# A change to a kernel

A Trainium2 kernel in raw Bass. Each change is traced through the code before it is run; then its result is given, and at the end why.

## The inputs

From the reference program:

~~~python
kernel_name = 'mk_prb_d1_jaxref_r8_8cc22e'
~~~

The reference program's inputs, by name, type and shape:

~~~text
L0_attn_x: float32 [32, 256, 128]
L0_attn_Wq: float32 [128, 128]
L0_attn_Wk: float32 [128, 128]
L0_attn_Wv: float32 [128, 256]
L0_attn_Wg: float32 [128, 256]
L0_attn_Wgk: float32 [128, 4]
L0_attn_bgk: float32 [4]
L0_attn_Wo: float32 [256, 128]
L0_attn_gnorm_w: float32 [64]
L0_ffn_gate_w: float32 [128, 8]
L0_ffn_w1: float32 [8, 128, 512]
L0_ffn_b1: float32 [8, 512]
L0_ffn_w2: float32 [8, 512, 128]
L0_ffn_b2: float32 [8, 128]
~~~

## The kernel

This version passes the check below. Parts that the changes do not touch are left out, as marked.

~~~python
from contextlib import ExitStack
import concourse.bass as bass
from concourse import mybir
ALU = mybir.AluOpType
ACT = mybir.ActivationFunctionType
AX = mybir.AxisListType
F32 = mybir.dt.float32
BF16 = mybir.dt.bfloat16
I32 = mybir.dt.int32
F32R = mybir.dt.float32r
P = 128
LN_EPS = 1e-5
RMS_EPS = 1e-5
GATE_NORM = 16.0
def turn(i, j, d, n):
    return i + (j + d) // n, (j + d) % n
def inside(i, j, d, n):
    return not isinstance(i, int) or 0 <= i * 2 + j + d < n
class Chain:
    def __init__(self, eng, sem, per_step):
        self.eng, self.sem, self.per_step = eng, sem, per_step
    def begin(self, step):
        self.base, self.n = step * self.per_step, 0
    def up(self, ins):
        ins.then_inc(self.sem, 1)
        self.n += 1
    def wait(self):
        self.eng.wait_ge(self.sem, self.base + self.n)
    def end(self):
        assert self.n == self.per_step
def build_layer(nc, x, Wq, Wk, Wv, Wg, Wgk, bgk, Wo, gnorm_w, gate_w, w1, b1, w2, b2, out):
    SEQS, SEQ, D = x.shape
    TOKENS = SEQS * SEQ
    TILES = TOKENS // P
    H = Wgk.shape[1]
    DK = Wq.shape[1] // H
    DV = Wv.shape[1] // H
    HV = H * DV
    EXP, _, FF = w1.shape
# ... lines 40 to 45 left out
    HT = TILES // 2
# ... lines 47 to 49 left out
    BLOCKS = TILES + EXP - 1
    TURNS = -(-BLOCKS // R)
    TAIL = BLOCKS - (TURNS - 1) * R
    ROWS = TURNS * R
    XW = D + 4
# ... lines 55 to 57 left out
    TE = TILES * EXP
    TH = TILES * H
    KC = TE // P
    BAND = (2 * KC - 1) * P
# ... lines 62 to 64 left out
    sorted_dram = nc.dram_tensor("sorted_rows", [ROWS * P, XW], F32).ap()
    gc_dram = nc.dram_tensor("decay_rows", [TH, P], F32).ap()
    eq_dram = nc.dram_tensor("decay_exp_rows", [TH, P], F32).ap()
    with ExitStack() as ctx:
        def sb(name, shape, dt=F32):
            return ctx.enter_context(nc.sbuf_tensor(name, shape, dt))
        def ps(name, shape):
            return ctx.enter_context(nc.psum_tensor(name, shape, F32))
        def sem(name):
            return ctx.enter_context(nc.semaphore(name))
# ... lines 75 to 80 left out
        before = sb("before", [P, P], BF16)
        onesb = sb("onesb", [P, P], BF16)
        band_i = sb("band_i", [P, BAND], I32)
        band = sb("band", [P, BAND], BF16)
        iota_i = sb("iota_i", [P, P], I32)
        iota_f = sb("iota_f", [P, P])
        ids = sb("ids", [P, TILES], I32)
# ... lines 88 to 91 left out
        headmask = sb("headmask", [P, HV])
# ... lines 93 to 106 left out
        xT_all = sb("xT_all", [P, SEQS, SEQ])
        w2_sb = xT_all[:, 0:EXP * FC * D // SEQ, :].rearrange("p s n -> p (s n)").rearrange("p (e c d) -> p e c d", c=FC, d=D)
        x_all = sb("x_all", [P, TILES, XW])
        stats = sb("stats", [P, TILES, 6])
        msum = sb("msum", [P, TILES])
        mdif = sb("mdif", [P, TILES])
        msq = sb("msq", [P, TILES])
        vpe = sb("vpe", [P, TILES])
        rstd = x_all[:, :, D + 2]
        lg = sb("lg", [P, TILES, NL])
        lmax = sb("lmax", [P, TILES])
        d_all = sb("d_all", [P, TILES, EXP])
        ex = sb("ex", [P, TILES, EXP])
# ... lines 120 to 128 left out
        e_k = sb("e_k", [P, TILES, H])
        gcT = sb("gcT", [P, 2, P])
        eqT = sb("eqT", [P, 2, P])
        val = sb("val", [P, TILES, EXP])
# ... lines 133 to 143 stand in the diff
        blank = sb("blank", [P, BR, XW])
        isge = sb("isge", [P, BLOCKS, EXP - 1])
        be_f = sb("be_f", [P, BLOCKS])
        be = sb("be", [P, BLOCKS], I32)
        x_hi = [sb(f"x_hi{j}", [P, SEQ], F32R) for j in range(2)]
# ... lines 149 to 153 left out
        qe = [sb(f"qe{j}", [P, P]) for j in range(2)]
        qk_sb = sb("qk_sb", [P, 2 * SEQ])
        kT = qk_sb[:, SEQ:2 * SEQ]
        v_sb = [sb(f"v_sb{j}", [P, 2, HV]) for j in range(2)]
        th = sb("th", [P, 2, HV])
        gate = [sb(f"gate{j}", [P, 2, HV]) for j in range(2)]
        kd = sb("kd", [P, H * DK])
        S_sb = sb("S_sb", [P, HV])
        pr = sb("pr", [P, 2, H * P])
# ... lines 163 to 167 left out
        on = sb("on", [P, 2, HV])
# ... lines 169 to 180 left out
        psKS = ps("psKS", [P, 512])
        psA = ps("psA", [P, 2, 512])
        psO = ps("psO", [P, 512])
        psT = ps("psT", [P, 512])
# ... lines 185 to 198 left out
        pool_consts = sem("pool_consts")
        dve_stats = sem("dve_stats")
        rstd_ready = sem("rstd_ready")
# ... lines 202 to 214 left out
        dve_route = sem("dve_route")
        act_decay = sem("act_decay")
        pe_decay = sem("pe_decay")
        ex_ready = sem("ex_ready")
        count_ready = sem("count_ready")
# ... lines 220 to 225 stand in the diff
        first_band = sem("first_band")
        band_made = sem("band_made")
        dve_late = sem("dve_late")
        wo_scaled = sem("wo_scaled")
        sort_cleared = sem("sort_cleared")
        placed = sem("placed")
# ... lines 232 to 238 left out
        s_ready = sem("s_ready")
        o_ready = sem("o_ready")
# ... lines 241 to 251 left out
        p_ready = sem("p_ready")
# ... lines 253 to 255 left out
        s_copied = sem("s_copied")
# ... lines 257 to 260 left out
        tick = sem("tick")
# ... lines 262 to 270 left out
        STATS_N = HT + 5
# ... lines 272 to 280 left out
        def _(sp):
# ... lines 282 to 320 left out
            def step(i, j):
                s = i * 2 + j
                if inside(i, j, 2, SEQS):
                    sp.wait_ge(qe_ready, s + 1)
                    load_eq(i + 1, j)
                if inside(i, j, -3, SEQS):
                    store_res(*turn(i, j, -3, 2))
                if inside(i, j, 2, SEQS):
                    sp.wait_ge(e_ready, s + 1)
                    load_gc(i + 1, j)
# ... lines 331 to 386 left out
        def _(pool):
            c = [0]
            def const(ins):
                ins.then_inc(pool_consts, 1)
                c[0] += 1
# ... lines 392 to 394 left out
            nc.gpsimd.affine_select(out=ident[:], in_=ident[:], pattern=[[1, P]], compare_op=ALU.is_equal,
                                    fill=0.0, base=0, channel_multiplier=-1).then_inc(first_consts, 1)
            nc.gpsimd.memset(centre[:], 1.0 - 1.0 / D).then_inc(first_consts, 1)
            pool.wait_ge(first_consts, 4)
            nc.gpsimd.affine_select(out=centre[:], in_=centre[:], pattern=[[1, P]], compare_op=ALU.is_equal,
                                    fill=-1.0 / D, base=0, channel_multiplier=-1).then_inc(first_consts, 1)
# ... lines 401 to 404 left out
            nc.gpsimd.memset(blank[:, :, D + 1:D + 2], float(TOKENS)).then_inc(blank_made, 1)
            const(nc.gpsimd.iota(band_i[:], pattern=[[1, BAND]], base=-(KC - 1) * P + BAND, channel_multiplier=-1))
            const(nc.gpsimd.memset(upto[:], 1.0 / GATE_NORM))
            const(nc.gpsimd.memset(sixteenth[:], 1.0 / GATE_NORM))
            const(nc.gpsimd.memset(neg_half_ident[:], -0.5))
            const(nc.gpsimd.memset(before[:], 1.0))
# ... lines 411 to 418 stand in the diff
            const(nc.gpsimd.affine_select(out=neg_half_ident[:], in_=neg_half_ident[:], pattern=[[1, P]], compare_op=ALU.is_equal,
# ... lines 420 to 425 stand in the diff
                const(nc.gpsimd.memset(qmask[h * DK:(h + 1) * DK, h % 2:h % 2 + 1], 1.0))
            pool.wait_ge(pool_consts, c[0])
# ... lines 428 to 434 stand in the diff
                pool.wait_ge(first_band, 1)
                nc.gpsimd.affine_select(out=band[:], in_=band[:], pattern=[[1, BAND]], compare_op=ALU.is_ge,
                                        fill=0.0, base=-(KC - 1) * P - 1, channel_multiplier=-1).then_inc(band_made, 1)
            def mask_dec(i, j):
                s = i * 2 + j
                pool.wait_ge(e_ready, s + 1)
                pool.sem_inc(tick, 1)
                nc.gpsimd.affine_select(out=E[j][:], in_=E[j][:], pattern=[[0, 2 * H], [1, P]], compare_op=ALU.is_ge,
                                        fill=0.0, base=0, channel_multiplier=-1).then_inc(e_masked, 1)
            def rms_step(i, j):
# ... lines 445 to 476 stand in the diff
                b = i * R + j
                pool.wait_ge(dve_y, (b + 1) * Y_N)
                pool.wait_ge(sidx_ready, b + 1)
                pool.sem_inc(tick, 1)
                nc.gpsimd.indirect_dma_start(out=out_rows, out_offset=bass.IndirectOffsetOnAxis(ap=sidx[j][:], axis=0),
                                             in_=yw[j][:], in_offset=None, bounds_check=TOKENS - 1, oob_is_err=False,
                                             compute_op=ALU.add).then_inc(scattered[j], 16)
# ... lines 484 to 495 left out
        def _(pe):
# ... lines 497 to 536 left out
            def decay_sums(a):
                pe.wait_ge(dve_route, ROUTE[f"g{a}"])
# ... lines 539 to 543 left out
                nc.tensor.matmul(psT[:, 0:P], lnv[:].rearrange("p t h -> p (t h)"), neg_half_ident[:], start=False, stop=True).then_inc(pe_decay, 1)
# ... lines 545 to 549 left out
            def transpose_b1():
                pe.wait_ge(small_loaded, SMALL * 16)
                pe.wait_ge(lg_copied, 2)
                nc.tensor.transpose(psT[:, 3 * P:3 * P + EXP * FC], b1_rows[:], ident[0:EXP * FC, 0:EXP * FC]).then_inc(b1_ps_ready, 1)
            oh = onehot[:].rearrange("p t e -> p (t e)")
            def count_tokens():
                pe.wait_ge(dve_route, ROUTE["onehot"])
                for a in range(KC):
                    last = nc.tensor.matmul(psT[:, 2 * P + a:2 * P + a + 1], oh[:, a * P:(a + 1) * P], onesb[:, 0:1], start=True, stop=True)
                last.then_inc(count_ready, 1)
            def count_totals():
# ... lines 561 to 576 stand in the diff
                pe.wait_ge(lo_ready, s + 1)
                parts = [(x_hi[j], w_hi), (x_hi[j], w_lo), (x_lo[j], w_hi)]
                if not (isinstance(i, int) and s == 0):
# ... lines 580 to 588 left out
            def proj_vg(i, j):
                s = i * 2 + j
                parts = [(x_hi[j], w_hi), (x_hi[j], w_lo), (x_lo[j], w_hi)]
                if not (isinstance(i, int) and s == 0):
# ... lines 593 to 595 left out
                    if not (isinstance(i, int) and s - 1 in BY_HALVES):
                        pe.wait_ge(p_ready, (s - 1) * 2 + 1)
# ... lines 598 to 601 left out
            def first_keys(i, j):
                s = i * 2 + j
                pe.wait_ge(qk_copied, s + 1)
                nc.tensor.transpose(psKS[:, 0:P], kT[:, 0:P], ident[:]).then_inc(k0_ready, 1)
            def scores(i, j):
# ... lines 607 to 612 stand in the diff
                        last = nc.tensor.matmul(ps_pair[h // 2][:, h % 2, k * P:(k + 1) * P], kT[rows_h, k * P:(k + 1) * P], qk_sb[rows_h, k * P:(k + 1) * P],
                                                start=True, stop=True)
                        if k == 1 and h % 2 == 1:
                            last.then_inc(a_ready, 1)
            def scores_by_halves(i, j):
                s = i * 2 + j
                if not (isinstance(i, int) and s == 0):
                    pe.wait_ge(p_ready, s * 2)
# ... lines 621 to 626 left out
                            last.then_inc(a_ready, 1)
            def state(i, j):
# ... lines 629 to 635 stand in the diff
                    pe.wait_ge(p_ready, (s + 1) * 2)
# ... lines 637 to 657 stand in the diff
                if not (isinstance(i, int) and s == 0):
                    pe.wait_ge(res_ready, s)
# ... lines 660 to 663 left out
            def project_out(i, j):
                s = i * 2 + j
                pe.wait_ge(oT_copied, s + 1)
                for k in range(2):
                    for a in range(2):
# ... lines 669 to 675 stand in the diff
                state(i, j)
                project_out(*turn(i, j, -2, 2))
# ... lines 678 to 683 stand in the diff
            pe.wait_ge(first_consts, 3)
            for a in range(8):
                nc.tensor.matmul(psT[:, 0:P], ident[:], ident[:], start=True, stop=True)
# ... lines 687 to 705 left out
            pe.wait_ge(pool_consts, POOL_CONSTS)
# ... lines 707 to 719 left out
            pe.wait_ge(dve_route, ROUTE["gdiff0"])
# ... lines 721 to 738 left out
            pe.wait_ge(dve_route, ROUTE["gdiff1"])
            transpose_on(0, 0)
# ... lines 741 to 748 stand in the diff
            last = SEQS // 2 - 1
            step(last, 0)
            psXT = [psQK, psKS]
            psY = [psA[:, 0, :], psA[:, 1, :]]
# ... lines 753 to 768 left out
            def layer2(i, j, e):
                b = i * R + j
                pe.wait_ge(gelu_done, b + 1)
                if isinstance(i, int) and b < 2:
                    pe.wait_ge(p_ready, SEQS * 2)
# ... lines 774 to 782 left out
            def block_step(i, j, back=True):
# ... lines 784 to 786 left out
                if not (isinstance(i, int) and i * R + j + 1 >= BLOCKS):
# ... lines 788 to 794 stand in the diff
            pe.wait_ge(qe_ready, SEQS)
# ... lines 796 to 819 left out
        def _(act):
# ... lines 821 to 846 left out
            def copy_lg(S):
                act.wait_ge(lg_ps_ready, S + 1)
                n = GT * GT
                nc.scalar.copy(lg[:, S * n:(S + 1) * n, :].rearrange("p (g k) n -> p g k n", k=GT),
                               psT[:].rearrange("p (k g n) -> p g k n", g=GT, n=LS)[:, :, :, 0:NL]).then_inc(lg_copied, 1)
            def log_var(a):
                act.wait_ge(dve_stats, (a + 1) * STATS_N)
                nc.scalar.activation(lnv[:], vpe[:, a * HT:(a + 1) * HT].unsqueeze(2).to_broadcast([P, HT, H]), ACT.Ln).then_inc(act_decay, 1)
            def inv_std(a):
                act.wait_ge(act_decay, a * DECAY_N + 1)
                nc.scalar.activation(rstd[:, a * HT:(a + 1) * HT], lnv[:, :, 0], ACT.Exp, scale=-0.5).then_inc(rstd_ready, 1)
            def log_gate(a):
                act.wait_ge(dve_route, ROUTE[f"az{a}"])
# ... lines 860 to 862 left out
            def decay_rows(a):
                act.wait_ge(pe_decay, [1, 4][a])
                nc.scalar.copy(gcT[:, a, :], psT[:, 0:P]).then_inc(act_decay, 1)
            def decay_exps(a):
                nc.scalar.activation(eqT[:, a, :], psT[:, 0:P], ACT.Exp).then_inc(act_decay, 1)
            def decay_keys(a):
                act.wait_ge(dve_route, ROUTE[f"gdiff{a}"])
                nc.scalar.activation(e_k[:, a * HT:(a + 1) * HT, :].rearrange("p t h -> p (t h)"), gdiff[:, a * HC:(a + 1) * HC], ACT.Exp).then_inc(act_decay, 1)
            def copy_b1():
# ... lines 872 to 878 stand in the diff
                s = i * 2 + j
                act.wait_ge(qk_ready, s + 1)
                if not (isinstance(i, int) and s == 0):
                    act.wait_ge(k0_ready, s)
                    act.wait_ge(a_ready, s * 2)
                if isinstance(i, int) and s in BY_HALVES:
                    for b in range(2):
                        nc.scalar.activation(qb[:, b, :], psQK[:, 0:SEQ], ACT.Identity, scale=qmask[:, b:b + 1])
                    nc.scalar.copy(kT, psQK[:, SEQ:2 * SEQ]).then_inc(qk_copied, 1)
# ... lines 888 to 898 left out
            def copy_v(i, j):
# ... lines 900 to 903 left out
                nc.scalar.copy(v_sb[j][:], psVG[:, :, 0:HV]).then_inc(v_copied, 1)
            def exp_dec(i, j):
                s = i * 2 + j
                act.wait_ge(gcB_loaded[j], (i + 1) * 16)
                if not (isinstance(i, int) and s < 2):
                    act.wait_ge(p_ready, (s - 1) * 2)
# ... lines 910 to 914 left out
            def square(i, j):
                s = i * 2 + j
                act.wait_ge(o_ready, s + 1)
                if not (isinstance(i, int) and s == 0):
                    act.wait_ge(dve_ms, (s - 1) * MS_N + 1)
                nc.scalar.activation(sq[:].rearrange("p k n -> p (k n)"), psO[:], ACT.Square).then_inc(sq_ready, 1)
            def copy_oT(i, j):
                s = i * 2 + j
                act.wait_ge(oT_ps_ready, s + 1)
                if not (isinstance(i, int) and s == 0):
                    act.wait_ge(wo_ready, s)
                nc.scalar.copy(oT[:].rearrange("p a t -> p (a t)"), psT[:]).then_inc(oT_copied, 1)
# ... lines 927 to 935 stand in the diff
                    copy_oT(*turn(i, j, -2, 2))
# ... lines 937 to 942 stand in the diff
            pad_wr()
            act.wait_ge(xT_copied, 1)
            split_hi(0, 0)
# ... lines 946 to 986 left out
            act.wait_ge(rstd_ready, 2)
# ... lines 988 to 994 left out
            split_hi(1, 1)
            copy_qk(1, 0)
            decay_keys(1)
# ... lines 998 to 1006 stand in the diff
            last = SEQS // 2 - 1
            for j in range(2):
                step(last, j)
            psXT = [psQK, psKS]
# ... lines 1011 to 1016 left out
            def gelu(i, j):
# ... lines 1018 to 1021 left out
                if isinstance(i, int) and b < 2:
                    act.wait_ge(*[(o_ready, SEQS - 1), (gate_ready, SEQS)][b])
# ... lines 1024 to 1050 left out
        def _(dve):
# ... lines 1052 to 1057 left out
            def variances(a):
                half = slice(a * HT, (a + 1) * HT)
# ... lines 1060 to 1074 left out
            def then(ins, name=None):
                c.up(ins)
                if name:
                    assert ROUTE[name] == c.n, (name, c.n)
                c.wait()
            def bc(ap, shape):
                return ap.to_broadcast(shape)
# ... lines 1082 to 1089 left out
            def decay_logits(a):
                half = slice(a * HT, (a + 1) * HT)
                dve.wait_ge(lg_copied, 2 * a + 2)
                dve.wait_ge(rstd_ready, a + 1)
# ... lines 1094 to 1106 left out
            def router_logits(a):
# ... lines 1108 to 1110 left out
                then(nc.vector.tensor_tensor(d, l, bc(m.unsqueeze(2), [P, HT, EXP]), ALU.subtract))
            def choose(a):
                t = a * HT
                v, m = val[:, t:t + HT, :], vmax[:, t:t + HT]
# ... lines 1115 to 1123 stand in the diff
                dve.wait_ge(band_step, 1)
# ... lines 1125 to 1177 stand in the diff
                s = i * 2 + j
                c_ms.begin(s)
                dve.wait_ge(sq_ready, s + 1)
                c_ms.up(nc.vector.tensor_reduce(ms[:], sq[:].rearrange("p k (h d) -> p (k h) d", d=DV), AX.X, ALU.add))
# ... lines 1182 to 1187 left out
            def take_q0():
                dve.wait_ge(qk_copied, 1)
                nc.vector.tensor_copy(qe[0][:], psQK[:, P:SEQ]).then_inc(q0_taken, 1)
            def scale_q0():
                dve.wait_ge(eqB_loaded[0], 16)
                dve.wait_ge(q0_taken, 1)
                nc.vector.tensor_tensor(qe[0][:], qe[0][:], eqB[0][:], ALU.mult).then_inc(qe_ready, 1)
            def scale_q(i, j):
                s = i * 2 + j
                dve.wait_ge(eqB_loaded[j], (i + 1) * 16)
                dve.wait_ge(qk_copied, s + 1)
                if not (isinstance(i, int) and s < 2):
                    dve.wait_ge(o_ready, s - 1)
                nc.vector.tensor_tensor(qe[j][:], psQK[:, P:SEQ], eqB[j][:], ALU.mult).then_inc(qe_ready, 1)
            def probs(i, j):
# ... lines 1203 to 1211 left out
                else:
                    for n, r in enumerate((1, 0)):
                        dve.wait_ge(a_ready, s * 2 + n + 1)
                        nc.vector.tensor_tensor(pr[:, r, :].rearrange("p (k b t) -> p b k t", k=2, b=2), ps_pair[r][:, :, 0:SEQ].rearrange("p b (k t) -> p b k t", k=2),
                                                E[j][:, :, r * SEQ:(r + 1) * SEQ].rearrange("p k (b t) -> p b k t", b=2), ALU.mult).then_inc(p_ready, 1)
            def decay_k(i, j):
                s = i * 2 + j
                dve.wait_ge(k0_ready, s + 1)
                nc.vector.tensor_tensor(kd[:].rearrange("p (h d) -> p h d", d=DK), psKS[:, 0:P].rearrange("p (h d) -> p h d", d=DK),
                                        bc(e_k[:, bass.ds(s * 2, 1), :].rearrange("p a h -> p (a h)").unsqueeze(2), [P, H, DK]), ALU.mult).then_inc(kd_ready, 1)
            def gated(i, j):
                s = i * 2 + j
                dve.wait_ge(sq_ready, s + 1)
                nc.vector.tensor_tensor(og[:].rearrange("p k n -> p (k n)"), psO[:], gate[j][:].rearrange("p k n -> p (k n)"), ALU.mult).then_inc(og_ready, 1)
            def normed(i, j):
                s = i * 2 + j
                dve.wait_ge(og_ready, s + 1)
                dve.wait_ge(rms_ready, s + 1)
                if not (isinstance(i, int) and s == 0):
                    dve.wait_ge(oT_ps_ready, s)
                nc.vector.tensor_tensor(on[:].rearrange("p k (h d) -> p (k h) d", d=DV), og[:].rearrange("p k (h d) -> p (k h) d", d=DV),
                                        bc(rms[:].unsqueeze(2), [P, 2 * H, DV]), ALU.mult).then_inc(dve_on, 1)
            def copy_state(i, j):
                s = i * 2 + j
# ... lines 1236 to 1242 stand in the diff
                dve.wait_ge(th_ready, s + 1)
                nc.vector.scalar_tensor_tensor(gate[j][:], th[:], 1.0, psVG[:, :, HV:2 * HV], ALU.add, ALU.mult).then_inc(gate_ready, 1)
            def residual(i, j):
                s = i * 2 + j
                dve.wait_ge(wo_ready, s + 1)
                if not (isinstance(i, int) and s < 2):
# ... lines 1249 to 1255 stand in the diff
                    decay_k(i, j)
                if aside:
                    aside()
                if inside(i, j, -1, SEQS):
                    mean_square(*turn(i, j, -1, 2))
                if inside(i, j, 2, SEQS):
                    split_lo(*turn(i, j, 2, 2))
                if inside(i, j, 0, SEQS):
# ... lines 1264 to 1279 stand in the diff
            statistics(2)
            statistics(3)
# ... lines 1282 to 1284 left out
            dve.wait_ge(pool_consts, POOL_CONSTS)
# ... lines 1286 to 1325 left out
            probs(0, 1)
            copy_state(0, 1)
# ... lines 1328 to 1341 stand in the diff
                for j in range(2):
                    step(i, j)
            last = SEQS // 2 - 1
            step(last, 0)
# ... lines 1346 to 1349 left out
            def copy_w(i, j, e):
                b = i * R + j
                if isinstance(i, int) and b < 4:
                    dve.wait_ge(*[(e_ready, SEQS - 1), (e_ready, SEQS), (p_ready, SEQS * 2 - 2), (p_ready, SEQS * 2)][b])
                else:
                    dve.wait_ge(gelu_done, b - 3)
                nc.vector.tensor_copy(wbuf[j % 4], w1b[:, bass.ds(e, 1), :].rearrange("p a n -> p (a n)")).then_inc(w_copied, 1)
            def norm_rows(i, j):
# ... lines 1358 to 1361 left out
                nc.vector.tensor_scalar(xgn[j % 4][:], xg[j][:, 0:D], xg[j][:, D + 2:D + 3], xg[j][:, D + 3:D + 4], ALU.mult, ALU.add).then_inc(xgn_ready, 1)
# ... lines 1363 to 1409 left out
            with dve.Fori(1, TURNS - 1) as i:
                e = expert_of(*turn(i, 0, 3, R))
                for j in range(R):
                    e = block_step(i, j, e)
# ... lines 1414 to 1424 stand in the diff
    import numpy as _np
    import concourse.bacc as _bacc
# ... lines 1427 to 1439 left out
~~~

## The check

Each version is built for the chip and then run in the instruction-level simulator with its race detector on. The run must end, and the outputs must be finite and agree with the reference within bounds. A version can fail by a data race, a semaphore race, a deadlock, NaN or inf, wrong values, a read of memory that it has not written, or a refusal by the build. The simulator fills memory that was never written with NaN and refuses most reads of bytes that still belong to an earlier tile.

## Change 1, to the kernel above

~~~diff
--- before.py
+++ after.py
@@ -133,11 +133,12 @@
         vmax = sb("vmax", [P, TILES])
         onehot = sb("onehot", [P, TILES, EXP], BF16)
         count = sb("count", [P, KC], BF16)
-        count_bc = sb("count_bc", [P, KC, P], BF16)
-        tot_i = sb("tot_i", [P, EXP], I32)
-        nb_i = sb("nb_i", [P, EXP], I32)
-        cb = [sb(f"cb{q}", [P, 2 * EXP]) for q in range(2)]
-        base = sb("base", [P, EXP])
+        tot_i = sb("tot_i", [EXP, P], I32)
+        nb_i = sb("nb_i", [EXP, P], I32)
+        nb = sb("nb", [EXP, P], BF16)
+        first_of = sb("first_of", [EXP, HT, EXP], BF16)
+        up_to_e = sb("up_to_e", [EXP, EXP], BF16)
+        ends = sb("ends", [P, EXP])
         slot_f = sb("slot_f", [P, TILES, EXP])
         pos = sb("pos", [P, TILES])
         pos_i = sb("pos_i", [P, TILES], I32)
@@ -220,6 +221,9 @@
         total_ready = sem("total_ready")
         slot_ready = sem("slot_ready")
         slot_read = sem("slot_read")
+        ends_ready = sem("ends_ready")
+        logits_scaled = sem("logits_scaled")
+        rows_made = sem("rows_made")
         blank_made = sem("blank_made")
         first_consts = sem("first_consts")
         band_step = sem("band_step")
@@ -411,8 +415,8 @@
             const(nc.gpsimd.memset(onesb[:], 1.0))
             const(nc.gpsimd.memset(headmask[:], 0.0))
             const(nc.gpsimd.memset(qmask[:], 0.0))
-            for q in range(2):
-                const(nc.gpsimd.memset(cb[q][:, 0:EXP], 0.0))
+            const(nc.gpsimd.memset(first_of[:], float(P)))
+            const(nc.gpsimd.memset(up_to_e[:], 1.0))
             pool.wait_ge(pool_consts, c[0])
             const(nc.gpsimd.affine_select(out=upto[:], in_=upto[:], pattern=[[1, P]], compare_op=ALU.is_ge,
                                           fill=0.0, base=0, channel_multiplier=-1))
@@ -420,6 +424,10 @@
                                           fill=0.0, base=0, channel_multiplier=-1))
             const(nc.gpsimd.affine_select(out=before[:], in_=before[:], pattern=[[1, P]], compare_op=ALU.is_ge,
                                           fill=0.0, base=-1, channel_multiplier=-1))
+            const(nc.gpsimd.affine_select(out=first_of[:], in_=first_of[:], pattern=[[0, HT], [1, EXP]], compare_op=ALU.is_ge,
+                                          fill=0.0, base=-1, channel_multiplier=-1))
+            const(nc.gpsimd.affine_select(out=up_to_e[:], in_=up_to_e[:], pattern=[[1, EXP]], compare_op=ALU.is_ge,
+                                          fill=0.0, base=0, channel_multiplier=-1))
             for h in range(H):
                 pool.wait_ge(pool_consts, c[0])
                 const(nc.gpsimd.memset(headmask[h * DK:(h + 1) * DK, h * DV:(h + 1) * DV], 1.0))
@@ -428,7 +436,10 @@
             const(nc.gpsimd.iota(iota_i[:], pattern=[[1, P]], base=0, channel_multiplier=0))
             const(nc.gpsimd.iota(ids[:], pattern=[[P, TILES]], base=0, channel_multiplier=1))
             const(nc.gpsimd.iota(rev_i[:], pattern=[[-1, EXP]], base=EXP, channel_multiplier=0))
+            pool.wait_ge(pool_consts, c[0])
+            const(nc.gpsimd.tensor_copy(iota_f[:], iota_i[:]))
             assert c[0] == POOL_CONSTS
+            nc.gpsimd.tensor_copy(x_all[:, :, D + 1], ids[:]).then_inc(rows_made, 1)
             pool.wait_ge(proj_loaded, 4 * 16)
             nc.gpsimd.tensor_scalar(wq_sb[:], wq_sb[:], float(DK) ** -0.5, None, ALU.mult).then_inc(wq_scaled, 1)
             def finish_band():
@@ -445,32 +456,43 @@
                 s = i * 2 + j
                 pool.wait_ge(dve_ms, (s + 1) * MS_N)
                 nc.gpsimd.tensor_tensor(rms[:], msn[:], neg_half[:, 0:2 * H], ALU.pow).then_inc(rms_ready, 1)
+            def row_terms():
+                pool.wait_ge(dve_stats, 2 * STATS_N)
+                pool.wait_ge(rstd_ready, 2)
+                nc.gpsimd.scalar_tensor_tensor(x_all[:, :, D + 3], msum[:], -0.5, rstd[:], ALU.mult, ALU.mult).then_inc(rows_made, 1)
+            def scale_logits():
+                pool.wait_ge(dve_route, ROUTE["onehot"])
+                nc.gpsimd.tensor_tensor(d_all[:], d_all[:], rstd[:].unsqueeze(2).to_broadcast([P, TILES, EXP]), ALU.mult).then_inc(logits_scaled, 1)
             def place_rows(t):
-                if t < TILES:
-                    pool.sem_inc(tick, 1)
-                    nc.gpsimd.indirect_dma_start(out=sorted_dram, out_offset=bass.IndirectOffsetOnAxis(ap=pos_i[:, t:t + 1], axis=0),
-                                                 in_=x_all[:, t, :], in_offset=None).then_inc(placed, 16)
+                pool.sem_inc(tick, 1)
+                nc.gpsimd.indirect_dma_start(out=sorted_dram, out_offset=bass.IndirectOffsetOnAxis(ap=pos_i[:, t:t + 1], axis=0),
+                                             in_=x_all[:, t, :], in_offset=None).then_inc(placed, 16)
             def step(s):
-                t = (s - PLACE_FROM) * 3
-                placing = s >= PLACE_FROM and t < TILES
+                t = placed_by(s - 1)
+                n = placed_by(s) - t
                 if s == 0:
                     mask_dec(0, 0)
+                    row_terms()
                 if s >= 1:
                     if s >= 2:
                         pool.wait_ge(dve_on, s - 1)
                     rms_step(*divmod(s - 1, 2))
+                if s == 1:
+                    scale_logits()
                 if s == 2:
                     finish_band()
                 if s == PLACE_FROM:
                     pool.wait_ge(dve_late, LATE)
+                    pool.wait_ge(rows_made, 2)
                     pool.wait_ge(sort_cleared, CLEARS * 16)
-                if placing:
+                if n:
                     place_rows(t)
                     place_rows(t + 1)
                 if s + 1 < SEQS:
                     mask_dec(*divmod(s + 1, 2))
-                if placing:
+                if n == 3:
                     place_rows(t + 2)
+            assert placed_by(SEQS) == TILES
             for s in range(SEQS + 1):
                 step(s)
             def scatter(i, j):
@@ -561,16 +583,21 @@
                 pe.wait_ge(dve_route, ROUTE["count"])
                 pe.wait_ge(band_made, 1)
                 for a in range(KC):
-                    last = nc.tensor.matmul(psT[:, 2 * P:2 * P + EXP], count_bc[:, a, :], band[:, BAND - EXP:BAND], start=(a == 0), stop=(a == KC - 1))
+                    last = nc.tensor.matmul(psT[0:EXP, 2 * P:3 * P], band[:, BAND - EXP:BAND], count[:, a:a + 1].to_broadcast([P, P]), start=(a == 0), stop=(a == KC - 1))
                 last.then_inc(total_ready, 1)
-            def slots(n):
-                at = slice(n * TE // 2, (n + 1) * TE // 2)
-                pe.wait_ge(dve_route, ROUTE["count"])
-                nc.tensor.matmul(psT[:, 2 * P:4 * P], before[:], oh[:, at], start=True, stop=False)
-                for a in range(KC):
-                    b = (KC - 1 - a) * P + n * TE // 2
-                    last = nc.tensor.matmul(psT[:, 2 * P:4 * P], count_bc[:, a, :], band[:, b:b + TE // 2], start=False, stop=(a == KC - 1))
-                last.then_inc(slot_ready, 1)
+            def block_ends():
+                pe.wait_ge(dve_route, ROUTE["nb"])
+                nc.tensor.matmul(psT[:, 2 * P:2 * P + EXP], nb[:], up_to_e[:], start=True, stop=True).then_inc(ends_ready, 1)
+            def slots():
+                pe.wait_ge(p_ready, (SLOTS_AT + 1) * 2)
+                for n in range(2):
+                    at = slice(n * TE // 2, (n + 1) * TE // 2)
+                    to = psA[:, n, SEQ:2 * SEQ]
+                    nc.tensor.matmul(to, before[:], oh[:, at], start=True, stop=False)
+                    for a in range(KC):
+                        b = (KC - 1 - a) * P + n * TE // 2
+                        nc.tensor.matmul(to, before[:], band[:, b:b + TE // 2], start=False, stop=False)
+                    nc.tensor.matmul(to, nb[:], first_of[:].rearrange("p t e -> p (t e)"), start=False, stop=True).then_inc(slot_ready, 1)
             def proj_qk(i, j):
                 s = i * 2 + j
                 pe.wait_ge(hi_ready, s + 1)
@@ -607,6 +634,8 @@
                 s = i * 2 + j
                 pe.wait_ge(p_ready, s * 2)
                 pe.wait_ge(gate_ready, s + 1)
+                if isinstance(i, int) and s == SLOTS_AT + 1:
+                    pe.wait_ge(slot_read, 2)
                 for k in range(2):
                     for h in HEADS_IN_TURN:
                         rows_h = slice(h * DK, (h + 1) * DK)
@@ -629,7 +658,10 @@
                 s = i * 2 + j
                 pe.wait_ge(kd_ready, s + 1)
                 pe.wait_ge(v_copied, s + 1)
-                nc.tensor.matmul(psKS[:, HV:2 * HV], kd[:], v_sb[j][:, 0, :], start=True, stop=True).then_inc(s_ready, 1)
+                for h in range(H):
+                    last = nc.tensor.matmul(psKS[h * DK:(h + 1) * DK, HV:HV + DV], kd[:, h * DK:(h + 1) * DK], v_sb[j][:, 0, h * DV:(h + 1) * DV],
+                                            start=True, stop=True)
+                last.then_inc(s_ready, 1)
             def own_half(i, j, k):
                 s = i * 2 + j
                 if k == 0:
@@ -637,21 +669,21 @@
                 for h in range(H):
                     for c in range(2):
                         t = k * SEQ + h % 2 * P + c * P // 2
-                        last = nc.tensor.matmul(psO[c * P // 2:(c + 1) * P // 2, k * HV + h * DV:k * HV + (h + 1) * DV], pr[:, h // 2, t:t + P // 2],
-                                                v_sb[j][:, k, h * DV:(h + 1) * DV], start=(k == 0 and h == 0), stop=(k == 1 and h == H - 1),
-                                                skip_group_check=True)
-                return last
+                        nc.tensor.matmul(psO[c * P // 2:(c + 1) * P // 2, k * HV + h * DV:k * HV + (h + 1) * DV], pr[:, h // 2, t:t + P // 2],
+                                         v_sb[j][:, k, h * DV:(h + 1) * DV], start=(k == 0 and h == 0), stop=False,
+                                         skip_group_check=True)
             def outputs(i, j):
                 s = i * 2 + j
                 if not (isinstance(i, int) and s == 0):
                     pe.wait_ge(og_ready, s)
                 own_half(i, j, 0)
+                own_half(i, j, 1)
                 pe.wait_ge(s_copied, s + 1)
                 pe.wait_ge(qe_ready, s + 1)
                 for c in range(2):
-                    nc.tensor.matmul(psO[c * P // 2:(c + 1) * P // 2, HV:2 * HV], qe[j][:, c * P // 2:(c + 1) * P // 2], S_sb[:],
-                                     start=False, stop=False, skip_group_check=True)
-                own_half(i, j, 1).then_inc(o_ready, 1)
+                    last = nc.tensor.matmul(psO[c * P // 2:(c + 1) * P // 2, HV:2 * HV], qe[j][:, c * P // 2:(c + 1) * P // 2], S_sb[:],
+                                            start=False, stop=(c == 1), skip_group_check=True)
+                last.then_inc(o_ready, 1)
             def transpose_on(i, j):
                 s = i * 2 + j
                 pe.wait_ge(dve_on, (s + 1))
@@ -669,7 +701,7 @@
                         last = nc.tensor.matmul(psT[:, k * D:(k + 1) * D], oT[:, 2 * k + a, :], wo_sb[:, a, :],
                                                 start=(a == 0), stop=(a == 1))
                 last.then_inc(wo_ready, 1)
-            def step(i, j, extra=None):
+            def step(i, j, extra=None, behind_vg=None):
                 first_keys(i, j)
                 proj_qk(*turn(i, j, 1, 2))
                 scores(i, j)
@@ -678,6 +710,8 @@
                 if extra:
                     extra()
                 proj_vg(*turn(i, j, 1, 2))
+                if behind_vg:
+                    behind_vg()
                 outputs(i, j)
                 transpose_on(*turn(i, j, -1, 2))
             xT_flat = xT_all[:].rearrange("p s n -> p (s n)")
@@ -741,8 +775,8 @@
             pe.wait_ge(wo_scaled, 2)
             step(1, 0, extra=count_tokens)
             step(1, 1, extra=count_totals)
-            step(2, 0, extra=lambda: slots(0))
-            step(2, 1, extra=lambda: slots(1))
+            step(2, 0, extra=block_ends, behind_vg=slots)
+            step(2, 1)
             with pe.Fori(3, SEQS // 2 - 1) as i:
                 for j in range(2):
                     step(i, j)
@@ -788,7 +822,7 @@
                     transpose_rows(*turn(i, j, 1, R))
                 if back:
                     layer2(*turn(i, j, -1, R), e)
-            pe.wait_ge(dve_late, LATE + 4)
+            pe.wait_ge(dve_late, LATE + 3)
             pe.wait_ge(w_loaded, W_LOADS * 16)
             first_keys(last, 1)
             scores_by_halves(last, 1)
@@ -872,7 +906,7 @@
                 act.wait_ge(pe_decay, 1)
                 nc.scalar.copy(w1b[:, :, FF:FF + FC], psT[:, 3 * P:3 * P + EXP * FC].rearrange("p (e c) -> p e c", c=FC)).then_inc(b1_copied, 1)
             def soft_exps():
-                act.wait_ge(dve_route, ROUTE["dr"])
+                act.wait_ge(logits_scaled, 1)
                 nc.scalar.activation(ex[:], d_all[:], ACT.Exp).then_inc(ex_ready, 1)
             ngcf = ngc[:].rearrange("p t h -> p (t h)")
             def copy_qk(i, j):
@@ -927,9 +961,7 @@
             def split_hi(i, j):
                 s = i * 2 + j
                 nc.scalar.copy(x_hi[j][:], xT_all[:, bass.ds(s, 1), :].rearrange("p a n -> p (a n)")).then_inc(hi_ready, 1)
-            def step(i, j):
-                if inside(i, j, 2, SEQS):
-                    split_hi(*turn(i, j, 2, 2))
+            def step(i, j, aside=None):
                 if inside(i, j, -1, SEQS):
                     square(*turn(i, j, -1, 2))
                 if inside(i, j, -2, SEQS):
@@ -937,6 +969,11 @@
                 if inside(i, j, 1, SEQS):
                     exp_dec(*turn(i, j, 1, 2))
                     copy_qk(*turn(i, j, 1, 2))
+                if inside(i, j, 2, SEQS):
+                    split_hi(*turn(i, j, 2, 2))
+                if aside:
+                    aside()
+                if inside(i, j, 1, SEQS):
                     tanh(*turn(i, j, 1, 2))
                     copy_v(*turn(i, j, 1, 2))
             copy_xT(0)
@@ -998,9 +1035,8 @@
             tanh(1, 0)
             copy_v(1, 0)
             exp_dec(1, 0)
-            step(1, 0)
+            step(1, 0, aside=soft_exps)
             step(1, 1)
-            soft_exps()
             with act.Fori(2, SEQS // 2 - 1) as i:
                 for j in range(2):
                     step(i, j)
@@ -1115,9 +1151,6 @@
                 then(nc.vector.scalar_tensor_tensor(v, d_all[:, t:t + HT, :], 0.0, bc(rev[:].unsqueeze(1), [P, HT, EXP]), ALU.is_equal, ALU.mult))
                 then(nc.vector.tensor_reduce(m, v, AX.X, ALU.max))
                 then(nc.vector.tensor_tensor(onehot[:, t:t + HT, :], v, bc(m.unsqueeze(2), [P, HT, EXP]), ALU.is_equal), "onehot" if a else None)
-            def scale_logits():
-                dve.wait_ge(rstd_ready, 2)
-                then(nc.vector.tensor_tensor(d_all[:], d_all[:], bc(rstd[:].unsqueeze(2), [P, TILES, EXP]), ALU.mult), "dr")
             def make_band():
                 dve.wait_ge(pool_consts, 1)
                 nc.vector.tensor_scalar(band_i[:], band_i[:], EXP - 1, None, ALU.bitwise_and).then_inc(band_step, 1)
@@ -1125,53 +1158,48 @@
                 nc.vector.tensor_scalar(band[:], band_i[:], 0, None, ALU.is_equal).then_inc(first_band, 1)
             def read_counts():
                 dve.wait_ge(count_ready, 1)
-                then(nc.vector.tensor_copy(count[:], psT[:, 2 * P:2 * P + KC]))
-            def spread_counts():
-                then(nc.vector.tensor_copy(count_bc[:], bc(count[:].unsqueeze(2), [P, KC, P])), "count")
+                then(nc.vector.tensor_copy(count[:], psT[:, 2 * P:2 * P + KC]), "count")
             def read_totals():
                 dve.wait_ge(total_ready, 1)
-                then(nc.vector.tensor_scalar(tot_i[:], psT[:, 2 * P:2 * P + EXP], float(P - 1), None, ALU.add))
-            def block_starts():
+                then(nc.vector.tensor_scalar(tot_i[:], psT[0:EXP, 2 * P:3 * P], float(P - 1), None, ALU.add))
+            def expert_blocks():
                 then(nc.vector.tensor_scalar(nb_i[:], tot_i[:], P.bit_length() - 1, None, ALU.arith_shift_right))
-                then(nc.vector.tensor_copy(cb[0][:, EXP:], nb_i[:]))
-                k, a = 1, 0
-                while k < EXP:
-                    then(nc.vector.tensor_tensor(cb[1 - a][:, EXP:], cb[a][:, EXP:], cb[a][:, EXP - k:2 * EXP - k], ALU.add))
-                    k, a = 2 * k, 1 - a
-                then(nc.vector.tensor_scalar(base[:], cb[a][:, EXP - 1:2 * EXP - 1], float(P), None, ALU.mult))
-                assert a == (EXP.bit_length() - 1) % 2
-            def read_slots(n):
-                half = slice(n * HT, (n + 1) * HT)
-                dve.wait_ge(slot_ready, n + 1)
-                nc.vector.tensor_tensor(slot_f[:, half, :], psT[:, 2 * P:4 * P].rearrange("p (t e) -> p t e", e=EXP),
-                                        bc(base[:].unsqueeze(1), [P, HT, EXP]), ALU.add).then_inc(slot_read, 1)
+                then(nc.vector.tensor_copy(nb[:], nb_i[:]), "nb")
+            def read_ends():
+                dve.wait_ge(ends_ready, 1)
+                then(nc.vector.tensor_copy(ends[:], psT[:, 2 * P:2 * P + EXP]))
+            def read_slots():
+                dve.wait_ge(slot_ready, 2)
+                for n in range(2):
+                    half = slice(n * HT, (n + 1) * HT)
+                    nc.vector.tensor_tensor(slot_f[:, half, :], psA[:, n, SEQ:2 * SEQ].rearrange("p (t e) -> p t e", e=EXP),
+                                            onehot[:, half, :], ALU.mult).then_inc(slot_read, 1)
             def positions():
                 dve.wait_ge(slot_read, 2)
-                then(nc.vector.tensor_tensor(slot_f[:], slot_f[:], onehot[:], ALU.mult))
                 then(nc.vector.tensor_reduce(pos[:], slot_f[:], AX.X, ALU.add), "all")
-            upto_e = cb[(EXP.bit_length() - 1) % 2][:, EXP:]
-            c_late = Chain(dve, dve_late, LATE + 4)
+            c_late = Chain(dve, dve_late, LATE + 3)
             c_late.begin(0)
             def late(ins):
                 c_late.up(ins)
                 c_late.wait()
-            def row_terms():
-                late(nc.vector.tensor_copy(x_all[:, :, D + 1], ids[:]))
-                late(nc.vector.scalar_tensor_tensor(x_all[:, :, D + 3], msum[:], -0.5, rstd[:], ALU.mult, ALU.mult))
-            def sort_data():
+            def sum_exps():
                 dve.wait_ge(ex_ready, 1)
                 late(nc.vector.tensor_reduce(sumex[:], ex[:], AX.X, ALU.add))
+            def weights():
                 late(nc.vector.reciprocal(x_all[:, :, D], sumex[:]))
+            def whole_positions():
+                positions()
                 late(nc.vector.tensor_copy(pos_i[:], pos[:]))
             def scale_wo():
                 dve.wait_ge(small_loaded, SMALL * 16)
                 for a in range(2):
                     nc.vector.tensor_scalar(wo_sb[:, a, :], wo_raw[:, a, :], gn_col[:, 0:1], float(DV) ** 0.5, ALU.mult, ALU.mult).then_inc(wo_scaled, 1)
+            def past_ends():
+                late(nc.vector.tensor_tensor(isge[:], bc(iota_f[:, 0:BLOCKS].unsqueeze(2), [P, BLOCKS, EXP - 1]),
+                                             bc(ends[:, 0:EXP - 1].unsqueeze(1), [P, BLOCKS, EXP - 1]), ALU.is_ge))
+            def count_past():
+                late(nc.vector.tensor_reduce(be_f[:], isge[:], AX.X, ALU.add))
             def block_experts():
-                late(nc.vector.tensor_copy(iota_f[:], iota_i[:]))
-                late(nc.vector.tensor_tensor(isge[:], bc(iota_f[:, 0:BLOCKS].unsqueeze(2), [P, BLOCKS, EXP - 1]),
-                                             bc(upto_e[:, 0:EXP - 1].unsqueeze(1), [P, BLOCKS, EXP - 1]), ALU.is_ge))
-                late(nc.vector.tensor_reduce(be_f[:], isge[:], AX.X, ALU.add))
                 late(nc.vector.tensor_copy(be[:], be_f[:]))
             c_ms = Chain(dve, dve_ms, MS_N)
             def mean_square(i, j):
@@ -1236,7 +1264,8 @@
                 dve.wait_ge(s_ready, s + 1)
                 if not (isinstance(i, int) and s == 0):
                     dve.wait_ge(o_ready, s)
-                nc.vector.tensor_tensor(S_sb[:], psKS[:, HV:2 * HV], headmask[:], ALU.mult).then_inc(s_copied, 1)
+                nc.vector.tensor_tensor(S_sb[:].rearrange("p (h d) -> p h d", d=DV), bc(psKS[:, HV:HV + DV].unsqueeze(1), [P, H, DV]),
+                                        headmask[:].rearrange("p (h d) -> p h d", d=DV), ALU.mult).then_inc(s_copied, 1)
             def make_gate(i, j):
                 s = i * 2 + j
                 dve.wait_ge(v_copied, s + 1)
@@ -1249,7 +1278,7 @@
                     dve.wait_ge(res_stored[j], i * 16)
                 nc.vector.tensor_tensor(res[j][:], psT[:, 0:2 * D].rearrange("p (k d) -> p k d", d=D), x_all[:, bass.ds(s * 2, 2), 0:D],
                                         ALU.add).then_inc(res_ready, 1)
-            def step(i, j, aside=None, read=None):
+            def step(i, j, aside=None, read=None, behind=None):
                 s = i * 2 + j
                 if inside(i, j, 0, SEQS):
                     make_gate(i, j)
@@ -1264,16 +1293,18 @@
                     probs(i, j)
                 if inside(i, j, -1, SEQS):
                     gated(*turn(i, j, -1, 2))
+                if inside(i, j, 1, SEQS):
+                    scale_q(*turn(i, j, 1, 2))
+                if inside(i, j, -1, SEQS):
+                    normed(*turn(i, j, -1, 2))
                 if inside(i, j, 0, SEQS):
                     copy_state(i, j)
-                if inside(i, j, -1, SEQS):
-                    normed(*turn(i, j, -1, 2))
-                if inside(i, j, 1, SEQS):
-                    scale_q(*turn(i, j, 1, 2))
                 if read:
                     read()
                 if inside(i, j, -2, SEQS):
                     residual(*turn(i, j, -2, 2))
+                if behind:
+                    behind()
             statistics(0)
             statistics(1)
             make_band()
@@ -1328,14 +1359,14 @@
             scale_q(1, 0)
             normed(0, 0)
             split_lo(1, 1)
-            step(1, 0, aside=scale_logits, read=read_counts)
-            step(1, 1, aside=spread_counts, read=read_totals)
+            step(1, 0, read=read_counts)
+            step(1, 1, aside=sum_exps, read=read_totals, behind=expert_blocks)
             dve.wait_ge(act_decay, 2 * DECAY_N)
-            step(2, 0, aside=block_starts, read=lambda: read_slots(0))
-            step(2, 1, aside=row_terms, read=lambda: read_slots(1))
-            step(3, 0, aside=positions)
-            step(3, 1, aside=sort_data)
-            step(4, 0, aside=block_experts)
+            step(2, 0, aside=weights, read=read_ends, behind=read_slots)
+            step(2, 1, aside=whole_positions)
+            step(3, 0, behind=past_ends)
+            step(3, 1, behind=count_past)
+            step(4, 0, behind=block_experts)
             step(4, 1)
             c_late.end()
             with dve.Fori(5, SEQS // 2 - 1) as i:
@@ -1414,11 +1445,17 @@
             e = expert_of(TURNS - 1, 3)
             for j in range(TAIL):
                 e = block_step(TURNS - 1, j, e)
-POOL_CONSTS = 24
-LATE = 5
+POOL_CONSTS = 27
+LATE = 3
 SMALL = 5
-PLACE_FROM = 7
-ROUTE = {"az0": 4, "g0": 5, "gdiff0": 7, "az1": 15, "g1": 18, "onehot": 21, "gdiff1": 23, "dr": 24, "count": 26, "all": 35}
+SLOTS_AT = 4
+PLACE_FROM, PLACE_TO = 5, 29
+def placed_by(s):
+    n = 0
+    for k in range(PLACE_FROM, min(s, PLACE_TO) + 1):
+        n += 3 if k % 2 == 0 or k >= PLACE_TO - 2 else 2
+    return n
+ROUTE = {"az0": 4, "g0": 5, "gdiff0": 7, "az1": 15, "g1": 18, "onehot": 21, "gdiff1": 23, "count": 24, "nb": 27, "all": 29}
 _INS = ["L0_attn_x", "L0_attn_Wq", "L0_attn_Wk", "L0_attn_Wv", "L0_attn_Wg", "L0_attn_Wgk", "L0_attn_bgk", "L0_attn_Wo",
         "L0_attn_gnorm_w", "L0_ffn_gate_w", "L0_ffn_w1", "L0_ffn_b1", "L0_ffn_w2", "L0_ffn_b2"]
 def kernel(**inputs):
~~~

### Trace

1. Hunks in diff order.
- SBUF: `count_bc`, `cb`, `base` go. `tot_i` and `nb_i` become [EXP, P]. `nb`, `first_of`, `up_to_e`, `ends` come.
- Semaphores `ends_ready`, `logits_scaled`, `rows_made` are added.
- Pool: two memsets replaced, two affine_selects added, `iota_f` copy and the token-id write into `x_all` column D+1 moved there, plus `row_terms` and `scale_logits`. The placement schedule becomes `placed_by`.
- PE: `count_totals` writes psT[0:EXP, 2P:3P]. `block_ends` writes psT[:, 2P:2P+EXP]. `slots` moves to the upper halves of the psA banks. `scores` gains a `slot_read` wait.
- PE: `state` becomes H small matmuls. `own_half`/`outputs` are reordered. Step gets `behind_vg`; `LATE + 3`.
- ACT: `soft_exps` waits on `logits_scaled`; step order changes.
- DVE: routing chain shortened, `read_slots` from psA, `copy_state` broadcasts one head width, step order changes, new asides.
- Constants: POOL_CONSTS 27, LATE 3, SLOTS_AT 4, new ROUTE.

2. Sizes. `psT[:, 2*P:4*P]` held TE // 2 columns, so TE = 512 and KC = 4. Two SEQ widths fill a 512-wide bank, so SEQ = 256 and a sequence is two tiles. `placed_by` over 5..29: even k in 6..28 gives 12 trips of 3, k = 27 and 29 give two more, the other 11 give 2. That is 42 + 22 = 64, fitting TILES = 64, EXP = 8, SEQS = 32. The assert closes.

3. Do the counts match? Pool constants: 24 - 2 + 2 memsets + 2 selects + 1 copy = 27. ROUTE: gdiff1 23, count 24, totals 25, `nb_i` 26, `nb` 27, ends 28, `pos` 29. Late: sum, reciprocal, `pos_i` make 3; three more make LATE + 3. All agree.

4. Are the new constants ready before use? The memsets of `first_of` and `up_to_e` precede `pool.wait_ge(pool_consts, c[0])`, then the selects run. PE waits `pool_consts, POOL_CONSTS` in the prologue. `first_of[k, t, e]` is 128 for e > k, and `up_to_e[k, e]` is 1 for e >= k. `iota_i` and `ids` are waited for by the added full wait before their copies. Closed.

5. Does psT survive around `block_ends`? In step(2,0), `project_out(2)` waits `oT_copied`, so ACT has read psT, and `block_ends` waits ROUTE["nb"] = 27, which follows the totals read. The next full write is `transpose_on(3)`, which waits `res_ready` 3. DVE issues `residual(2)` after `read_ends`, whose `then` waits for its completion. Closed.

6. Does psA survive around `slots`? `pe.wait_ge(p_ready, (SLOTS_AT + 1) * 2)` is 10, so both probability reads of sequence 4 are done. DVE emits probs(4) before `read_slots` in that step, so there is no cycle. `scores(5)` waits `slot_read` 2, which both DVE reads supply. Closed.

7. Does the Pool work form a cycle? Pool step 0 waits `rstd_ready` 2 and 2*STATS_N, prologue results. Step 1 runs rms_step(0), then `scale_logits` on onehot (21). ACT takes `logits_scaled` in step(1,0), DVE takes `ex_ready` in step(1,1). Placement at s = 5 needs `dve_late` 3, issued at the start of DVE step(2,1); mask_dec(5) was already issued in Pool step 4. No cycle in the printed lines. The `d_all` readers `choose(0)` and `choose(1)` precede onehot in the chain.

8. `state` now writes psKS[h*DK:(h+1)*DK, HV:HV+DV] from the head's own columns. Row group h holds the diagonal block. `copy_state` repeats it over heads, and `headmask` keeps block h. Equal to the old masked product. With DK = P/H = 32 (TH is 256 in the two gcT halves, so H = 4), each output starts at a quadrant boundary, and the Trainium skill's PSUM page makes `first_mm` clearing per bank and quadrant, so the heads do not disturb each other. Closed.

9. `outputs`: k = 0, h = 0 carries start for each c. Later columns find clear bits and overwrite, then the state matmul adds over HV:2*HV. Moving the second own half earlier keeps one clear per quadrant. `o_ready` sits on the last matmul, and matmuls complete in order on PE. Closed.

10. `count_totals`: stationary band[:, BAND-EXP:BAND] is [128, 8], moving is `count[:, a:a+1]` broadcast to [P, P]. Output [e, m] is the total of expert e, the same for every m. Adding 127 and shifting by 7 gives blocks. `nb` as stationary with `up_to_e` gives inclusive ends on all partitions; with `first_of` it gives 128 times the blocks of earlier experts. Right.

11. `slots`: the first term `before[:]` with `oh[:, at]` gives, for token m, how many tokens k < m of that tile chose e. The second term must add the counts of all earlier tiles for e. The old line was `count_bc[:, a, :], band[:, b:b + TE // 2]`, where count_bc[k, m] = count[k]. The new line is `nc.tensor.matmul(to, before[:], band[:, b:b + TE // 2], start=False, stop=False)`. Is `before` a substitute for the counts?

12. `before[k, m]` is 1 for m > k and 0 otherwise, by its memset and select. The new output is the number of rows k < m of chunk a whose band entry is 1, with no count in it. Trial: m = 0. Every before[k, 0] is 0, so the second term is 0 in every tile. Token 0 of tile 0 and token 0 of tile 1, both choosing expert e, get slot 128*start(e) + 0. The right value for the second is count(tile 0, e) higher. Trial: m = 127, tile 63. Of the rows in each chunk nearly one in 8 matches, so the sum is about 63 where the right value is about 63 tiles' counts, near 1000 for even routing.

13. Does another line restore the counts? `count` is read afterwards only by `count_totals`. `read_slots` multiplies by onehot, `positions` reduces, `whole_positions` converts. Nothing adds the counts back. Within an expert all offsets are at most 127 + 63 = 190, so with about 1024 tokens per expert most positions repeat across tiles.

14. Effect: `place_rows` writes tokens of different tiles to the same row of `sorted_dram`. Overwritten tokens are never gathered, and their rows of out lack the expert contribution. Could the index leave the tensor? The offset is at most 190 past the expert start, and the buffer holds at least TILES + EXP - 1 = 71 blocks, so for ordinary routing it stays inside. Rows not placed should still be the blank ones, with token id TOKENS, skipped by `bounds_check=TOKENS - 1`. The blanking is indicated by `sort_cleared`. Values stay finite.

15. Could the repeated positions be reported as a race instead? Within one tile, positions of one expert rise strictly with m, so one DMA has no duplicates. Across tiles the placement DMAs are unordered by any printed wait, and overlapping rows are then a real overlap. The passing code issues them equally unordered into one tensor, so a detector acting on the whole tensor would not have passed it; one that resolves run-time addresses could report it. That leaves a smaller chance of a race report.

16. Weighing: semaphore counts, PSUM reuse and new constants close. The certain fault is the stationary operand `before[:]` in the band matmuls of `slots`, which drops the earlier tiles' counts on every schedule. The forecast is finite but wrong outputs, with a race on the duplicate sorted rows as the lesser possibility.

Verdict before the run: it gives wrong values (chance of passing: 3 in 100).

### Result

The version was refused by the build.

~~~text
ValueError: I-823: Engine Pool is invalid for TensorScalarPtr instruction. Must be DVE. A scalar_tensor_tensor runs only on the Vector engine (DVE), and the compiler refuses the program. Use nc.vector.scalar_tensor_tensor
  line 390, in build_layer: @block.gpsimd
  line 497, in _: step(s)
  line 475, in step: row_terms()
  line 462, in row_terms: nc.gpsimd.scalar_tensor_tensor(x_all[:, :, D + 3], msum[:], -0.5, rstd[:], ALU.mult, ALU.mult).then_inc(rows_made, 1)
~~~

## Trying a fix

The message rejects `row_terms`: change 1 moved its `scalar_tensor_tensor` from `nc.vector` to `nc.gpsimd`, but this instruction exists only on DVE. A repair can form -0.5 * `msum` * `rstd` with Pool operations that the kernel already uses. A `tensor_tensor` followed by an in-place `tensor_scalar` keeps the work on Pool and leaves the `LATE` counts alone. The two need a wait on `rows_made` 2 between them, and `step` must then wait for 3. No other printed Pool call uses the refused instruction. The build stopped before the fault of trace steps 11 to 13 could run: `slots` multiplies `band` by `before[:]` where the removed `count_bc` supplied the counts. The broadcast `count[:, a:a + 1]`, as in `count_totals`, restores them as the stationary operand, so that line is mended too.

~~~diff
--- before.py
+++ after.py
@@ -460,5 +460,7 @@
                 pool.wait_ge(dve_stats, 2 * STATS_N)
                 pool.wait_ge(rstd_ready, 2)
-                nc.gpsimd.scalar_tensor_tensor(x_all[:, :, D + 3], msum[:], -0.5, rstd[:], ALU.mult, ALU.mult).then_inc(rows_made, 1)
+                nc.gpsimd.tensor_tensor(x_all[:, :, D + 3], msum[:], rstd[:], ALU.mult).then_inc(rows_made, 1)
+                pool.wait_ge(rows_made, 2)
+                nc.gpsimd.tensor_scalar(x_all[:, :, D + 3], x_all[:, :, D + 3], -0.5, None, ALU.mult).then_inc(rows_made, 1)
             def scale_logits():
                 pool.wait_ge(dve_route, ROUTE["onehot"])
@@ -484,5 +486,5 @@
                 if s == PLACE_FROM:
                     pool.wait_ge(dve_late, LATE)
-                    pool.wait_ge(rows_made, 2)
+                    pool.wait_ge(rows_made, 3)
                     pool.wait_ge(sort_cleared, CLEARS * 16)
                 if n:
@@ -597,5 +599,5 @@
                     for a in range(KC):
                         b = (KC - 1 - a) * P + n * TE // 2
-                        nc.tensor.matmul(to, before[:], band[:, b:b + TE // 2], start=False, stop=False)
+                        nc.tensor.matmul(to, count[:, a:a + 1].to_broadcast([P, P]), band[:, b:b + TE // 2], start=False, stop=False)
                     nc.tensor.matmul(to, nb[:], first_of[:].rearrange("p t e -> p (t e)"), start=False, stop=True).then_inc(slot_ready, 1)
             def proj_qk(i, j):
~~~

Pool now issues only `tensor_tensor` and `tensor_scalar` here. `rows_made` reaches 1 by the id copy, 2 by the product and 3 by the scaling, so placement sees both columns. The count operand restores distinct positions; PE has already waited for `nb`, which follows `count`. The remaining risks are a step-zero stationary operand, which is printed only as a moving one so far, and a race or ordering fault of the large change in left-out lines. Chance of passing: 80 in 100.

The patched version passed the check.

The run confirms that the build accepts the split and that both mends together give right values without a race in the simulator; the patched version was not run on a chip. Neither mend was run alone, so wrong values from `before[:]` were never observed. The patch cures the fault for the check and keeps the work on Pool, at the cost of one more Pool instruction and wait. Returning the product to DVE's `late` chain, with its counts raised, is another place to mend.

## Why change 1 failed

The deciding rule comes from the message: a `scalar_tensor_tensor` runs on DVE only. The refusal depends on the pairing of engine and instruction, so no wait or value matters. Before the change the same operation stood in the Vector block as `late(nc.vector.scalar_tensor_tensor(...))`, which kept it within the rule. The split obeys it and gives the same product, since a factor of -0.5 only halves and negates.

On a chip. The build refuses this version, so no program exists and nothing reaches a chip.

The trace in hindsight. Step 7 was the miss. It asked only "Does the Pool work form a cycle?" and checked the waits of `row_terms`. It never asked whether Pool accepts the instruction, and step 1 recorded the move without naming the operation. The diff itself prints the warning: the removed line is `nc.vector.scalar_tensor_tensor`, the added one `nc.gpsimd.scalar_tensor_tensor`, and every other printed use of that instruction is on `nc.vector`. The printed Pool arithmetic uses `tensor_scalar` and `tensor_tensor`, and the patched version needs only those two. The printed code alone marks the move as a new pairing; knowing the builder's rule settles it.

The fault in steps 11 to 13 stands as read from the code, but no run showed its wrong values: the build refused the failing version, and the patched version has the counts as the stationary operand. Step 16 ranked that fault first, although a build refusal is met before any value exists.

To carry over. When a change moves an instruction from `nc.vector` to `nc.gpsimd`, check first that the Pool engine accepts that instruction form at all; here `scalar_tensor_tensor` is refused, while the split into `tensor_tensor` and `tensor_scalar` is accepted.
